# A change to a kernel

A Trainium2 kernel in raw Bass. Each change is traced through the code before it is run; then its result is given, and at the end why.

## The inputs

From the reference program:

~~~python
kernel_name = 'mk_seq_preln_d1_jaxref_r4_5c32e5'
_drawn_inputs = setup_inputs
def setup_inputs(seed: int=0):
    np.random.seed(seed)
    _w = jnp.asarray
    def _L0_attn_setup():
        import jax, jax.numpy as jnp
        import numpy as np
        B, T, D, C = (4, 2048, 256, 64)
        key = jax.random.key(seed)
        k1, k2, k3 = jax.random.split(key, 3)
        out = jax.random.normal(k1, (B, T, D), jnp.float32)
        W_write = jax.random.normal(k2, (D, D), jnp.float32) / np.float32(np.sqrt(D))
        W_read = jax.random.normal(k3, (D, D), jnp.float32) / np.float32(np.sqrt(D))
        decay = jnp.float32(4.6)
        log_alpha = jnp.log(jnp.float32(0.03))
        return {'out': out, 'W_write': W_write, 'W_read': W_read, 'decay': decay, 'log_alpha': log_alpha}
    _L0_attn_in = _L0_attn_setup()
    def _L0_ffn_setup():
        import jax, jax.numpy as jnp
        import numpy as np
        HID = 256
        INTER = 1024
        RDIM = 128
        HEADS = 4
        NUM_EXPERTS = 4096
        NUM_KEYS = 128
        TOPK = 8
        B, T = (2, 512)
        key = jax.random.key(seed)
        ks = jax.random.split(key, 8)
        s = lambda fan_in: 1.0 / np.sqrt(fan_in)
        return {'hidden_states': jax.random.normal(ks[0], (B, T, HID), jnp.float32), 'Wq': jax.random.normal(ks[1], (HEADS * RDIM, HID), jnp.float32) * s(HID), 'keys': jax.random.normal(ks[2], (HEADS, NUM_KEYS, 2, RDIM // 2), jnp.float32) * s(RDIM // 2), 'down_embed': jax.random.normal(ks[3], (NUM_EXPERTS, HID), jnp.float32) * 0.02, 'up_embed': jax.random.normal(ks[4], (NUM_EXPERTS, HID), jnp.float32) * 0.02, 'Wg': jax.random.normal(ks[5], (INTER, HID), jnp.float32) * s(HID), 'Wu': jax.random.normal(ks[6], (INTER, HID), jnp.float32) * s(HID), 'Wd': jax.random.normal(ks[7], (HID, INTER), jnp.float32) * s(INTER)}
    _L0_ffn_in = _L0_ffn_setup()
    _d = {'L0_attn_out': _L0_attn_in['out'], 'L0_attn_W_write': _L0_attn_in['W_write'], 'L0_attn_W_read': _L0_attn_in['W_read'], 'L0_attn_decay': _L0_attn_in['decay'], 'L0_attn_log_alpha': _L0_attn_in['log_alpha'], 'L0_ffn_Wq': _L0_ffn_in['Wq'], 'L0_ffn_keys': _L0_ffn_in['keys'], 'L0_ffn_down_embed': _L0_ffn_in['down_embed'], 'L0_ffn_up_embed': _L0_ffn_in['up_embed'], 'L0_ffn_Wg': _L0_ffn_in['Wg'], 'L0_ffn_Wu': _L0_ffn_in['Wu'], 'L0_ffn_Wd': _L0_ffn_in['Wd']}
    _x0 = _d['L0_attn_out']
    _d['L0_attn_out'] = jax.random.normal(jax.random.fold_in(jax.random.key(seed), 1), (8, 512, 256), dtype=_x0.dtype)
    del _x0
    return _d
def setup_inputs(seed=0):
    import zlib
    import numpy as np
    out = dict(_drawn_inputs(seed))
    spreads = {}
    factors = {'L0_ffn_Wq': 8.0, 'L0_ffn_keys': 8.0, 'L0_ffn_down_embed': 8.0, 'L0_ffn_up_embed': 8.0}
    for name, (base, spread) in spreads.items():
        noise = np.random.default_rng([zlib.crc32(name.encode()), seed]).standard_normal(out[name].shape)
        drawn = base * np.exp(spread * noise) if base else spread * noise
        out[name] = jnp.asarray(drawn.astype(out[name].dtype))
    for name, factor in factors.items():
        out[name] = (out[name] * factor).astype(out[name].dtype)
    return out
~~~

## The kernel

This version passes the check below. Parts that the changes do not touch are left out, as marked.

~~~python
from contextlib import ExitStack
import concourse.bass as bass
from concourse import mybir
ALU = mybir.AluOpType
ACT = mybir.ActivationFunctionType
F32, F16, I32, U32 = mybir.dt.float32, mybir.dt.float16, mybir.dt.int32, mybir.dt.uint32
AX_X = mybir.AxisListType.X
P = 128
NB, T, D = 8, 512, 256
NQ = T // P
KC = D // P
INTER, NIC = 1024, 1024 // P
HEADS, NK, TOPK, HALF = 4, 128, 8, 64
PAIRS = HEADS * TOPK
NE = 4096
# ... lines 16 to 19 left out
X_SCALE = 2.0 ** 10
W_SCALE = 2.0 ** 14
P_SCALE = 2.0 ** 12
RSQRT_SEED = 0x5F3759DF
EXPONENT = 0x7F800000
PIECE = 2048
NPIECE = 2 * KC * NE // PIECE
HALVES = ((0, 0), (0, 1), (1, 0))
def dense_kernel(nc, x, wwrite, wreadT, decay, log_alpha, wq, keys, emb, wg, wu, wd,
                 ident_d, diffs_d, causal_d, iota_d, rank_d, qmask_d, x2_d, tab_d, x1_d, out):
    ctx = ExitStack()
    with ctx:
        ARENA = 36400
        arena = ctx.enter_context(nc.sbuf_tensor("arena", [P, ARENA], F32))
# ... lines 34 to 41 left out
        def sem(name):
            if name not in sems:
                sems[name] = ctx.enter_context(nc.semaphore(name))
            return sems[name]
# ... lines 46 to 59 left out
        raw_gu = e.take(2 * KC * INTER)
        raw_wd = e.take(NIC * D)
        kf32 = e.take(KC * 2 * HEADS * NK)
# ... lines 63 to 68 left out
        max_piece = e.take(PIECE)
        a = Region(arena)
        xin = a.take(NQ * D).rearrange("p (q d) -> p q d", q=NQ)
        xhat = a.take(NQ * D).rearrange("p (q d) -> p q d", q=NQ)
        xT = a.take(KC * (T + 2)).rearrange("p (k t) -> p k t", k=KC)
        v_sb = a.take(NQ * D).rearrange("p (q d) -> p q d", q=NQ)
        split_piece = arena[:, 0:2 * PIECE].rearrange("p (n c) -> p n c", n=2)
# ... lines 76 to 84 left out
        wgu_s = a.take(4 * KC * INTER, F16).rearrange("p (s g k n) -> p s g k n", s=2, g=2, k=KC)
        wd_s = a.take(2 * NIC * D, F16).rearrange("p (s c d) -> p s c d", s=2, c=NIC)
        kf_s = a.take(2 * KC * 2 * HEADS * NK, F16).rearrange("p (s k n) -> p s k n", s=2, k=KC)
        sim = a.take(NQ * 8 * NK).rearrange("p (q g k) -> p q g k", q=NQ, g=8)
        h_s = a.take(2 * NIC * T, F16).rearrange("p (s c t) -> p s c t", s=2, c=NIC)
        gate = a.take(2 * T).rearrange("p (n t) -> p n t", n=2)
        h32 = a.take(2 * T).rearrange("p (n t) -> p n t", n=2)
# ... lines 92 to 118 left out
        x2_sb = c.take(2 * 2 * KC * TH, F16).rearrange("p (n s k t) -> p n s k t", n=2, s=2, k=KC)
# ... lines 120 to 122 left out
        def col(n, k=1):
            return scal[:, n:n + k]
        KF, WG, WU, WD_, DN, UP = range(6)
        mx, mxr, pw, rp, ws = (8 * n for n in range(5))
        SIM_OUT, GATE_IN, H_SCALE, MLP_OUT, Z_IN, PROB, EXP_OUT = range(40, 47)
        DEC, LA, NEG, POS, NAB, EXPN, LNN, LOGG, ALPHA = range(48, 57)
        def embs_part(m):
            down = down_s[:, m].rearrange("p k e -> p (k e)")
            upp = up_s[:, m].rearrange("p i d -> p (i d)")
            half = NPIECE // 2
            def piece(n):
# ... lines 134 to 139 stand in the diff
        x1_q = x1_d.rearrange("b (q t) d -> b t q d", t=P)
        def at(v, b):
            return v[bass.ds(b, 1)]
        block = ctx.enter_context(nc.Block())
        @block.sync
        def _(sp):
            def load_x(b):
                sp.dma_start(xin, at(x_q, b).rearrange("o t q d -> (o t) q d")).then_inc(sem("x_in"), 16)
            load_x(0)
            for dst, src in ((ident[:, :], ident_d), (ww_sb, wwrite.rearrange("(k p) d -> p k d", p=P)),
# ... lines 150 to 152 left out
                sp.dma_start(dst, src).then_inc(sem("const_in"), 16)
            sp.dma_start(wq_sb, wq.rearrange("(g n) d -> n g d", n=HALF)).then_inc(sem("wq_in"), 16)
            sp.dma_start(keys_sb, keys).then_inc(sem("wq_in"), 16)
            sp.dma_start(raw_gu[:, 0:KC * INTER], wg).then_inc(sem("mlp_in"), 16)
            sp.dma_start(raw_gu[:, KC * INTER:2 * KC * INTER], wu).then_inc(sem("mlp_in"), 16)
            sp.dma_start(raw_wd, wd).then_inc(sem("mlp_in"), 16)
            sp.dma_start(max_piece, emb[:, 0:PIECE]).then_inc(sem("piece_in"), 16)
            def prefetch(b):
                sp.wait_ge(sem("xin_used"), b + 1)
                load_x(b + 1)
# ... lines 163 to 171 stand in the diff
                    sp.dma_start(tab_d[bass.ds(b, 1), h].rearrange("o p n t -> (o p) n t"),
# ... lines 173 to 194 stand in the diff
            sp.wait_ge(sem("first_done"), 4)
            def load_tile(b, h):
                src = x2_d[bass.ds(b, 1)].rearrange("o p s k (q t) -> (o p) (s k q) t", q=NQ)[:, :, h * TQ:(h + 1) * TQ]
                sp.dma_start(x2_sb[:, h].rearrange("p s k (q t) -> p (s k q) t", q=NQ), src).then_inc(sem(f"x2_in{h}"), 16)
            def load_tab(b, h):
                sp.dma_start(tab_sb[:, h], tab_d[bass.ds(b, 1), h].rearrange("o p n t -> (o p) n t")).then_inc(sem(f"tab_in{h}"), 16)
            def rows(v, b, h, q):
                return v[bass.ds(b, 1), q * P + h * TQ:q * P + (h + 1) * TQ].rearrange("o t d -> (o t) d")
            def load_res(b, h):
                for q in range(NQ):
                    sp.dma_start(res[(q % 2) * TQ:(q % 2 + 1) * TQ, h, q // 2], rows(x1_d, b, h, q)).then_inc(sem(f"res_in{h}"), 16)
            def store(b, h):
                sp.wait_ge(sem("fin"), 4 * b + 2 * h + 2)
                for q in range(NQ):
                    sp.dma_start(rows(out, b, h, q), fin[(q % 2) * TQ:(q % 2 + 1) * TQ, h, q // 2]).then_inc(sem(f"stored{h}"), 16)
# ... lines 210 to 233 left out
        def _(pe):
# ... lines 235 to 255 left out
            def t1(b):
                transpose_rows(xhat, b, 0, "xhat", "t1_full")
            def values_scores(b):
# ... lines 259 to 273 left out
            def reads(b):
# ... lines 275 to 283 left out
            def t2(b):
                transpose_rows(x2n, b, 5, "x2n", "t2_full")
            def similarities(b):
                pe.wait_ge(sem("x2_lo"), 2 * b + 2)
                for q in range(NQ):
                    for n in range(2):
                        pe.wait_ge(sem(f"sim_free{n}"), (6 - n) * b + q)
                        last = three(bank[2 + n][:, :], lambda s, k: x2s[:, s, k, q * P:(q + 1) * P],
                                     lambda s, k: kf_s[:, s, k, n * 512:(n + 1) * 512])
                        last.then_inc(sem("sim_full"), 1)
            def three(dst, stat, mov, ks=KC):
# ... lines 295 to 300 left out
            def mlp_up(b, c):
                pe.wait_ge(sem(f"mlp_free{c % 2}"), 4 * b + c // 2)
                for g in range(2):
                    last = three(bank[4 + 2 * (c % 2) + g][:, :], lambda s, k: wgu_s[:, s, g, k, c * P:(c + 1) * P],
                                 lambda s, k: x2s[:, s, k])
                last.then_inc(sem("gu_full"), 1)
# ... lines 307 to 322 stand in the diff
            pe.wait_ge(sem("wc"), 1)
            t1(0)
# ... lines 325 to 351 stand in the diff
            pe.wait_ge(sem("first_done"), 4)
            def z(b, h, s):
                pe.wait_ge(sem(f"z_free{s % 2}"), 16 * b + 8 * h + s // 2)
# ... lines 355 to 385 left out
            def tile(b, h, rest):
                for s in range(16):
                    n, m = divmod(s + 2, 16)
                    if n <= rest:
                        z(*after(b, h, n), m)
                    if n + 1 <= rest:
                        scatter(*after(b, h, n + 1), m)
                    up(b, h, s)
            for s in range(18):
# ... lines 395 to 401 stand in the diff
            tile(NB - 1, 1, 0)
        @block.scalar
        def _(act):
            def copy(dst, src, scale=1.0):
                return act.activation(dst, src, ACT.Copy, scale=scale)
# ... lines 407 to 413 left out
            copy(wc.rearrange("p k d -> p (k d)"), bank[0][:, :], col(ALPHA)).then_inc(sem("wc"), 1)
            act.wait_ge(sem("scal_chain"), 4)
            act.activation(decay_tab, diffs, ACT.Exp, scale=col(LOGG)).then_inc(sem("act_scal"), 1)
            def xT_out(b):
                for k in range(KC):
                    act.wait_ge(sem("t1_full"), 2 * b + k + 1)
                    copy(xT[:, k, 1:1 + T], bank[k][:, :]).then_inc(sem("xT"), 1)
                    act.wait_ge(sem("xT"), 2 * b + k + 1)
                    act.sem_inc(sem(f"att_free{k}"), 1)
            def v_out(b):
                for n in range(2):
                    act.wait_ge(sem("v_full"), 2 * b + n + 1)
                    copy(v_sb[:, 2 * n:2 * n + 2].rearrange("p q d -> p (q d)"), bank[n][:, :]).then_inc(sem("v"), 1)
                    act.wait_ge(sem("v"), 2 * b + n + 1)
                    act.sem_inc(sem(f"att_free{n}"), 1)
            def x2_hi(b):
                act.wait_ge(sem("x2_out"), 16 * b)
                for k in range(KC):
                    act.wait_ge(sem("t2_full"), 2 * b + k + 1)
                    act.activation(x2s[:, 0, k], bank[k][:, :], ACT.Copy, scale=X_SCALE).then_inc(sem("x2_hi"), 1)
            def sim_out(b, q):
                for n in range(2):
                    act.wait_ge(sem("sim_full"), 8 * b + 2 * q + n + 1)
                    if n == 0 and q == 0:
                        act.wait_ge(sem("topped"), NQ * b)
                    copy(sim[:, q, 4 * n:4 * n + 4].rearrange("p g k -> p (g k)"), bank[2 + n][:, :],
                         col(SIM_OUT)).then_inc(sem("sim"), 1)
                    act.wait_ge(sem("sim"), 8 * b + 2 * q + n + 1)
                    act.sem_inc(sem(f"sim_free{n}"), 1)
            def silu_gate(b, c):
                act.wait_ge(sem("gu_full"), NIC * b + c + 1)
                act.wait_ge(sem(f"mlp_free{c % 2}"), 4 * b + c // 2)
                act.activation(gate[:, c % 2], bank[4 + 2 * (c % 2)][:, :], ACT.Silu, scale=col(GATE_IN)).then_inc(sem("gate"), 1)
            def h_hi(b, c):
                act.wait_ge(sem("h32"), NIC * b + c + 1)
                act.wait_ge(sem("down_full"), 2 * b)
                copy(h_s[:, 0, c], h32[:, c % 2]).then_inc(sem("h_hi"), 1)
            def exp_scores(b):
                act.wait_ge(sem("esub"), b + 1)
                act.activation(esub, esub, ACT.Exp).then_inc(sem("exped"), 1)
            def tab_hi(b):
                act.wait_ge(sem("tab_full"), b + 1)
                act.wait_ge(sem("tab_out"), 32 * b)
                act.activation(tab16[:, 0:2], bank[2][:, 0:2 * P].rearrange("p (n h t) -> p n h t", n=2, h=2),
                               ACT.Copy).then_inc(sem("tab_ij"), 1)
                act.activation(tab16[:, 2], bank[2][:, 2 * P:3 * P].rearrange("p (h t) -> p h t", h=2),
                               ACT.Copy, scale=P_SCALE).then_inc(sem("tab_hi"), 1)
            act.wait_ge(sem("kf_full"), 1)
            for k in range(4):
                copy(kf32[:, k * 512:(k + 1) * 512], bank[4 + k][:, :]).then_inc(sem("kf32"), 1)
            xT_out(0)
# ... lines 465 to 506 stand in the diff
            def silu_of(b, h, s):
                act.wait_ge(sem("z"), 32 * b + 16 * h + s + 1)
                act.wait_ge(sem(f"s_free{s % 2}"), 16 * b + 8 * h + s // 2)
                act.activation(silu_z[:, s % 2], bank[s % 2][:, :], ACT.Silu, scale=col(Z_IN)).then_inc(sem(f"z_free{s % 2}"), 1)
            def g_hi(b, h, s):
# ... lines 512 to 514 left out
                copy(g_s[:, s % 2, 0].rearrange("p i t -> p (i t)"), g32[:, s % 2]).then_inc(sem("g_hi"), 1)
            def p_out(b, h, s):
# ... lines 517 to 519 left out
                act.activation(p_sb[:, h, :, :, 4 * s:4 * s + 4], bank[2 + s % 2][:, :].rearrange("p (t q i) -> p i q t", t=4, q=NQ),
                               ACT.Copy, scale=col(PROB)).then_inc(sem(f"p_free{s % 2}"), 1)
# ... lines 522 to 531 left out
            for s in range(18):
                p_out(*after(0, 0, s // 16), s % 16)
# ... lines 534 to 540 stand in the diff
            tile(NB - 1, 1, 0)
        @block.vector
        def _(dve):
            def chained(name, base=0):
                count = [0]
                def link(ins):
                    count[0] += 1
                    ins.then_inc(sem(name), 1)
                    dve.wait_ge(sem(name), base + count[0])
                return link
            def split(dst, src, scale, hi):
                return dve.scalar_tensor_tensor(dst, src, scale, hi, ALU.mult, ALU.subtract)
            def step_past():
                dve.sem_inc(sem("dve_steps"), 1)
            def rsqrt(link):
                link(dve.tensor_scalar(ve, mv[:, :, 1], EPS, None, ALU.add))
                link(dve.tensor_scalar(nh, ve, -0.5, None, ALU.mult))
                link(dve.tensor_scalar(r0.bitcast(I32), ve.bitcast(I32), 1, None, ALU.arith_shift_right))
                link(dve.tensor_scalar(r1.bitcast(I32), r0.bitcast(I32), -1.0, float(RSQRT_SEED), ALU.mult, ALU.add))
# ... lines 560 to 567 left out
            def normalise(dst, src, link, done):
# ... lines 569 to 576 left out
                for q in range(NQ):
                    last = dve.tensor_scalar(dst[:, q], src[:, q], mv[:, q, 0:1], r[:, q:q + 1], ALU.subtract, ALU.mult)
                last.then_inc(sem(done), 1)
            LN_LINKS = 2 + 4 + 9
            def ln1(b):
                link = chained("ln1_chain", LN_LINKS * b)
                dve.wait_ge(sem("x_in"), 16 * b + 16)
# ... lines 584 to 591 stand in the diff
                    dve.wait_ge(sem("s_full"), NQ * b + s + 1)
# ... lines 593 to 599 stand in the diff
                for n in range(2):
                    dve.wait_ge(sem("r_full"), 2 * b + n + 1)
                    dve.tensor_tensor(x1[:, 2 * n:2 * n + 2].rearrange("p q d -> p (q d)"), bank[n][:, :],
                                      xin[:, 2 * n:2 * n + 2].rearrange("p q d -> p (q d)"), ALU.add).then_inc(sem("x1"), 1)
# ... lines 604 to 609 stand in the diff
            def x2_lo(b):
                for k in range(KC):
                    dve.wait_ge(sem("x2_hi"), 2 * b + k + 1)
                    split(x2s[:, 1, k], bank[k][:, :], X_SCALE, x2s[:, 0, k]).then_inc(sem("x2_lo"), 1)
                    dve.wait_ge(sem("x2_lo"), 2 * b + k + 1)
                    dve.sem_inc(sem(f"att_free{k}"), 1)
            def top8(b, q):
# ... lines 617 to 645 left out
            def ranks(b):
                dve.wait_ge(sem("probs"), b)
                dve.tensor_scalar(rank_of[0], besti, 3, None, ALU.logical_shift_right)
                dve.tensor_scalar(rank_of[1], besti, 7, None, ALU.bitwise_and).then_inc(sem("ranks"), 1)
                dve.wait_ge(sem("ranks"), b + 1)
# ... lines 651 to 658 left out
            def indices(b):
                dve.wait_ge(sem("picks"), b + 1)
                dve.wait_ge(sem("tab_full"), b)
                dve.wait_ge(sem("indices"), b)
                dve.tensor_scalar(past, pick[0], float(NI), float(P - 1), ALU.is_ge, ALU.mult).then_inc(sem("past"), 1)
                dve.tensor_scalar(table[:, 0], pick[0], float(NI - 1), None, ALU.min)
                dve.wait_ge(sem("past"), b + 1)
                dve.tensor_tensor(table[:, 1], pick[1], past, ALU.max).then_inc(sem("indices"), 1)
            def softmax(b):
                link = chained("softmax_chain", 2 * b)
# ... lines 669 to 671 left out
                link(dve.tensor_reduce(esum, e3, AX_X, ALU.add))
                link(dve.reciprocal(esum, esum))
                dve.tensor_tensor(table[:, 2, :].rearrange("p (g k) -> p g k", k=8), e3,
                                  esum.unsqueeze(2).to_broadcast([P, NQ * HEADS, 8]), ALU.mult).then_inc(sem("probs"), 1)
            def hidden(b, c):
                dve.wait_ge(sem("gate"), NIC * b + c + 1)
                dve.wait_ge(sem("h_lo"), NIC * b + max(c - 1, 0))
                dve.scalar_tensor_tensor(h32[:, c % 2], bank[5 + 2 * (c % 2)][:, :], col(H_SCALE), gate[:, c % 2],
# ... lines 680 to 688 stand in the diff
                for q in range(NQ):
                    dve.wait_ge(sem("down_full"), 2 * b + q // 2 + 1)
                    dve.scalar_tensor_tensor(x1m[:, q], bank[2 + q // 2][:, (q % 2) * D:(q % 2 + 1) * D], col(MLP_OUT),
                                             x1k[:, q], ALU.mult, ALU.add).then_inc(sem("x1m"), 1)
                    if q % 2:
                        dve.wait_ge(sem("x1m"), NQ * b + q + 1)
                        dve.sem_inc(sem(f"sim_free{q // 2}"), 1)
            def tab_lo(b):
                dve.wait_ge(sem("tab_hi"), b + 1)
                dve.wait_ge(sem("tab_ij"), b + 1)
                split(tab16[:, 3], bank[2][:, 2 * P:3 * P].rearrange("p (h t) -> p h t", h=2), P_SCALE,
                      tab16[:, 2]).then_inc(sem("tab_lo"), 1)
                dve.wait_ge(sem("tab_lo"), b + 1)
                dve.sem_inc(sem("sim_free0"), 1)
            dve.wait_ge(sem("const_in"), 160)
            dve.tensor_scalar(col(NEG), col(DEC), -1.0, None, ALU.mult).then_inc(sem("scal_chain"), 1)
# ... lines 705 to 708 left out
            ln1(0)
            dve.wait_ge(sem("act_scal"), 2)
            dve.wait_ge(sem("scal_chain"), 3)
            dve.scalar_tensor_tensor(col(LOGG), col(POS), -1.0, col(LNN), ALU.mult, ALU.subtract).then_inc(sem("scal_chain"), 1)
            dve.wait_ge(sem("act_scal"), 4)
            dve.tensor_tensor(decay_tab, decay_tab, causal, ALU.mult).then_inc(sem("decay_tab"), 1)
# ... lines 715 to 717 left out
            for n, v in ((WG, raw_gu[:, 0:KC * INTER]), (WU, raw_gu[:, KC * INTER:]), (WD_, raw_wd)):
                dve.tensor_reduce(col(mx + n), v, AX_X, ALU.max, apply_absolute_value=True).then_inc(sem("w_max"), 1)
            dve.wait_ge(sem("kf32"), 4)
            dve.tensor_reduce(col(mx + KF), kf32, AX_X, ALU.max, apply_absolute_value=True).then_inc(sem("w_max"), 1)
            def scales(first, n, link):
                link(dve.tensor_scalar(col(mxr + first, n), col(mxr + first, n), 1e-30, None, ALU.max))
# ... lines 724 to 731 stand in the diff
            link(dve.tensor_scalar(col(SIM_OUT), col(pw + KF), 1.0 / (X_SCALE * W_SCALE), None, ALU.mult))
            link(dve.tensor_scalar(col(GATE_IN), col(pw + WG), 1.0 / (X_SCALE * W_SCALE), None, ALU.mult))
            link(dve.tensor_scalar(col(H_SCALE), col(rp + WG), 1.0 / (8 * X_SCALE * W_SCALE), None, ALU.mult))
# ... lines 735 to 821 stand in the diff
                dve.wait_ge(sem(f"z_free{s % 2}"), 16 * b + 8 * h + s // 2 + 1)
                if not (isinstance(b, int) and b == h == s == 0):
# ... lines 824 to 827 left out
                dve.tensor_tensor(g32[:, s % 2].rearrange("p (i q t) -> p i q t", i=2, q=NQ),
                                  silu_z[:, s % 2].rearrange("p (i q t) -> p i q t", i=2, q=NQ),
                                  p_sb[:, h, 2 * s:2 * s + 2], ALU.mult).then_inc(sem(f"s_free{s % 2}"), 1)
                if s == 15:
                    dve.wait_ge(sem("s_free1"), 16 * b + 8 * h + 8)
                    dve.wait_ge(sem("s_free0"), 16 * b + 8 * h + 8)
                    dve.sem_inc(sem("p_used"), 1)
            def g_lo(b, h, s):
                dve.wait_ge(sem("g_hi"), 32 * b + 16 * h + s + 1)
                dve.tensor_tensor(g_s[:, s % 2, 1].rearrange("p i t -> p (i t)"), g32[:, s % 2],
                                  g_s[:, s % 2, 0].rearrange("p i t -> p (i t)"), ALU.subtract).then_inc(sem("g_lo"), 1)
            def build_a(b, h, c, step):
# ... lines 840 to 899 left out
            with dve.Fori(1, NB - 1) as b:
# ... lines 901 to 903 left out
            tile(NB - 1, 1, 0)
            finish(NB - 1, 1)
# ... lines 906 to 918 stand in the diff
                G = NQ * HEADS
                n = [0]
                def link(ins):
                    n[0] += 1
                    ins.then_inc(sem("sel_chain"), 1)
                    pool.wait_ge(sem("sel_chain"), SEL * b + n[0])
                for g in range(2):
                    link(pool.tensor_tensor(hit2, hit[g], topf[:, g].unsqueeze(2).to_broadcast([P, G, 8, 8]), ALU.mult))
                    link(pool.tensor_tensor(hit[g][:, :, :, 0:4], hit2[:, :, :, 0:4], hit2[:, :, :, 4:8], ALU.add))
                    link(pool.tensor_tensor(hit2[:, :, :, 0:2], hit[g][:, :, :, 0:2], hit[g][:, :, :, 2:4], ALU.add))
# ... lines 929 to 943 stand in the diff
            pool.wait_ge(sem("first_done"), 4)
            def differ_b(b, h, c):
# ... lines 946 to 949 left out
                pool.tensor_tensor(b_sb[:, c % 2], iota[:, :].unsqueeze(1).to_broadcast([P, 16, P]),
                                   tab_sb[:, h, 1, 16 * c:16 * c + 16].unsqueeze(2).to_broadcast([P, 16, P]),
                                   ALU.subtract).then_inc(sem("b_differ"), 1)
            for n in range(8):
                differ_b(0, n // 4, n % 4)
            with pool.Fori(1, NB) as b:
# ... lines 956 to 1000 left out
~~~

## The check

Each version is built for the chip and then run in the instruction-level simulator with its race detector on. The run must end, and the outputs must be finite and agree with the reference within bounds. A version can fail by a data race, a semaphore race, a deadlock, NaN or inf, wrong values, a read of memory that it has not written, or a refusal by the build. The simulator fills memory that was never written with NaN and refuses most reads of bytes that still belong to an earlier tile.

## Change 1, to the kernel above

~~~diff
--- before.py
+++ after.py
@@ -134,6 +134,9 @@
                 v = down if n < half else upp
                 return v[:, (n % half) * PIECE:(n % half + 1) * PIECE]
             return piece
+        def weight_parts(m):
+            return (kf_s[:, m].rearrange("p k n -> p (k n)"), wgu_s[:, m, 0].rearrange("p k n -> p (k n)"),
+                    wgu_s[:, m, 1].rearrange("p k n -> p (k n)"), wd_s[:, m].rearrange("p c d -> p (c d)"))
         def after(b, h, n):
             return b + (h + n) // 2, (h + n) % 2
         x_q = x.rearrange("b (q t) d -> b t q d", t=P)
@@ -163,9 +166,10 @@
             def store_x2(b):
                 sp.wait_ge(sem("x2_lo"), 2 * b + 2)
                 sp.dma_start(x2_d[bass.ds(b, 1)].rearrange("o p s k t -> (o p) s k t"), x2s).then_inc(sem("x2_out"), 16)
-            def store_ffn(b):
+            def store_rows(b):
                 sp.wait_ge(sem("x1m"), NQ * b + NQ)
                 sp.dma_start(at(x1_q, b).rearrange("o t q d -> (o t) q d"), x1m).then_inc(sem("x1_out"), 16)
+            def store_table(b):
                 sp.wait_ge(sem("tab_ij"), b + 1)
                 sp.wait_ge(sem("tab_lo"), b + 1)
                 for h in range(2):
@@ -173,22 +177,27 @@
                                  tab16[:, :, h]).then_inc(sem("tab_out"), 16)
             prefetch(0)
             store_x2(0)
-            def step(b, more):
+            def step(b, first, more):
                 sp.wait_ge(sem("piece_max"), b + 1)
                 sp.dma_start(max_piece, emb[:, bass.ds(b * PIECE + PIECE, PIECE)]).then_inc(sem("piece_in"), 16)
+                if not first:
+                    store_table(b - 1)
                 if more:
                     prefetch(b + 1)
                 store_x2(b + 1)
-                store_ffn(b)
-            with sp.Fori(0, NB - 2) as b:
-                step(b, True)
-            step(NB - 2, False)
+                store_rows(b)
+            step(0, True, True)
+            with sp.Fori(1, NB - 2) as b:
+                step(b, False, True)
+            step(NB - 2, False, False)
             sp.wait_ge(sem("attn_room_free"), 1)
             for n in range(NPIECE):
                 if n >= 2:
-                    sp.wait_ge(sem("emb_lo"), n - 1)
+                    sp.wait_ge(sem(f"emb_lo{n % 2}"), n // 2)
                 sp.dma_start(split_piece[:, n % 2], emb[:, n * PIECE:(n + 1) * PIECE]).then_inc(sem(f"split_in{n % 2}"), 16)
-            store_ffn(NB - 1)
+            store_table(NB - 2)
+            store_rows(NB - 1)
+            store_table(NB - 1)
             sp.wait_ge(sem("x2_out"), 16 * NB)
             sp.wait_ge(sem("x1_out"), 16 * NB)
             sp.wait_ge(sem("tab_out"), 2 * 16 * NB)
@@ -307,16 +316,16 @@
             def mlp_down(b):
                 pe.wait_ge(sem("h_lo"), NIC * b + NIC)
                 for n in range(2):
-                    pe.wait_ge(sem(f"sim_free{n}"), (6 - n) * b + 4)
+                    pe.wait_ge(sem(f"sim_free{n}"), (6 - n) * b + 5 - n)
                     for q in (2 * n, 2 * n + 1):
                         last = three(bank[2 + n][:, (q % 2) * D:(q % 2 + 1) * D],
                                      lambda s, k: h_s[:, s, k, q * P:(q + 1) * P],
                                      lambda s, k: wd_s[:, s, k, :], ks=NIC)
                     last.then_inc(sem("down_full"), 1)
-            def table_t(b):
+            def table_t(b, uses):
                 pe.wait_ge(sem("indices"), b + 1)
                 pe.wait_ge(sem("probs"), b + 1)
-                pe.wait_ge(sem("sim_free0"), 6 * b + 5)
+                pe.wait_ge(sem("sim_free0"), uses)
                 for n in range(3):
                     last = pe.transpose(bank[2][:, n * P:(n + 1) * P], table[:, n, :], ident[:, :])
                 last.then_inc(sem("tab_full"), 1)
@@ -325,27 +334,32 @@
             values_scores(0)
             reads(0)
             t2(0)
-            pe.wait_ge(sem("split_w"), 1)
-            with pe.Fori(0, NB - 1) as b:
+            pe.wait_ge(sem("kf_lo"), 1)
+            def sequence(b, first=False, last=False):
                 similarities(b)
-                t1(b + 1)
+                if not last:
+                    t1(b + 1)
+                if first:
+                    pe.wait_ge(sem("mlp_lo"), 3)
                 mlp_up(b, 0)
                 mlp_up(b, 1)
-                values_scores(b + 1)
+                if not first:
+                    table_t(b - 1, 6 * b + NQ)
+                if not last:
+                    values_scores(b + 1)
                 mlp_up(b, 2)
-                mlp_up(b, 3)
-                reads(b + 1)
-                for c in range(4, NIC):
+                if not last:
+                    reads(b + 1)
+                for c in range(3, NIC):
                     mlp_up(b, c)
-                t2(b + 1)
+                if not last:
+                    t2(b + 1)
                 mlp_down(b)
-                table_t(b)
-            b = NB - 1
-            similarities(b)
-            for c in range(NIC):
-                mlp_up(b, c)
-            mlp_down(b)
-            table_t(b)
+            sequence(0, first=True)
+            with pe.Fori(1, NB - 1) as b:
+                sequence(b)
+            sequence(NB - 1, last=True)
+            table_t(NB - 1, 6 * NB)
             pe.wait_ge(sem("tab_ij"), NB)
             pe.wait_ge(sem("tab_lo"), NB)
             pe.transpose(bank[3][:, 0:P], ident[:, :], ident[:, :]).then_inc(sem("first_done"), 1)
@@ -395,7 +409,9 @@
                 scatter(*after(0, 0, s // 16), s % 16)
             z(0, 0, 0)
             z(0, 0, 1)
-            with pe.Fori(0, NB - 1) as b:
+            tile(0, 0, 2)
+            tile(0, 1, 2)
+            with pe.Fori(1, NB - 1) as b:
                 tile(b, 0, 2)
                 tile(b, 1, 2)
             tile(NB - 1, 0, 1)
@@ -465,42 +481,67 @@
             v_out(0)
             act.wait_ge(sem("w_scales"), 1)
             act.wait_ge(sem("kf32"), 4)
-            copy(wgu_s[:, 0, 0].rearrange("p k n -> p (k n)"), raw_gu[:, 0:KC * INTER], col(ws + WG)).then_inc(sem("w_hi"), 1)
-            copy(wgu_s[:, 0, 1].rearrange("p k n -> p (k n)"), raw_gu[:, KC * INTER:], col(ws + WU)).then_inc(sem("w_hi"), 1)
-            copy(wd_s[:, 0].rearrange("p c d -> p (c d)"), raw_wd, col(ws + WD_)).then_inc(sem("w_hi"), 1)
-            copy(kf_s[:, 0].rearrange("p k n -> p (k n)"), kf32, col(ws + KF)).then_inc(sem("w_hi"), 1)
+            kp, gp, up_, dp = weight_parts(0)
+            copy(kp, kf32, col(ws + KF)).then_inc(sem("w_hi"), 1)
+            copy(gp, raw_gu[:, 0:KC * INTER], col(ws + WG)).then_inc(sem("w_hi"), 1)
+            copy(up_, raw_gu[:, KC * INTER:], col(ws + WU)).then_inc(sem("u_hi"), 1)
+            act.wait_ge(sem("u_hi"), 1)
+            copy(raw_gu[:, KC * INTER:], raw_gu[:, KC * INTER:], col(ws + WU)).then_inc(sem("u_hi"), 1)
             x2_hi(0)
-            with act.Fori(0, NB - 1) as b:
-                for q in range(NQ):
-                    sim_out(b, q)
-                xT_out(b + 1)
+            copy(dp, raw_wd, col(ws + WD_)).then_inc(sem("d_hi"), 1)
+            act.wait_ge(sem("d_hi"), 1)
+            copy(raw_wd, raw_wd, col(ws + WD_)).then_inc(sem("d_hi"), 1)
+            def sequence(b, first=False, last=False):
+                if not first:
+                    exp_scores(b - 1)
+                sim_out(b, 0)
+                sim_out(b, 1)
+                sim_out(b, 2)
+                sim_out(b, 3)
+                if not last:
+                    xT_out(b + 1)
                 silu_gate(b, 0)
                 silu_gate(b, 1)
                 h_hi(b, 0)
-                v_out(b + 1)
-                for c in range(2, NIC):
+                if not first:
+                    tab_hi(b - 1)
+                if not last:
+                    v_out(b + 1)
+                if last:
+                    emb_high(0)
+                silu_gate(b, 2)
+                h_hi(b, 1)
+                for c in range(3, NIC):
+                    if last:
+                        emb_high(c - 2)
+                        if c == 4:
+                            exp_scores(b)
                     silu_gate(b, c)
                     h_hi(b, c - 1)
                 h_hi(b, NIC - 1)
-                x2_hi(b + 1)
-                exp_scores(b)
-                tab_hi(b)
+                if not last:
+                    x2_hi(b + 1)
+            emb_hi = embs_part(0)
+            def emb_high(n):
+                scale = col(ws + (DN if n < NPIECE // 2 else UP))
+                if n == 0:
+                    act.wait_ge(sem("e_scales"), 1)
+                act.wait_ge(sem(f"split_in{n % 2}"), 16 * (n // 2 + 1))
+                if n % 2:
+                    copy(split_piece[:, 1], split_piece[:, 1], scale).then_inc(sem("scaled"), 1)
+                    act.wait_ge(sem("scaled"), n // 2 + 1)
+                    scale = 1.0
+                copy(emb_hi(n), split_piece[:, n % 2], scale).then_inc(sem(f"emb_hi{n % 2}"), 1)
+            sequence(0, first=True)
+            with act.Fori(1, NB - 1) as b:
+                sequence(b)
             b = NB - 1
-            for q in range(NQ):
-                sim_out(b, q)
-            silu_gate(b, 0)
-            for c in range(1, NIC):
-                silu_gate(b, c)
-                h_hi(b, c - 1)
-            h_hi(b, NIC - 1)
-            exp_scores(b)
-            emb_hi = embs_part(0)
-            act.wait_ge(sem("e_scales"), 1)
-            for n in range(NPIECE):
-                act.wait_ge(sem(f"split_in{n % 2}"), 16 * (n // 2 + 1))
-                copy(emb_hi(n), split_piece[:, n % 2], col(ws + (DN if n < NPIECE // 2 else UP))).then_inc(sem("emb_hi"), 1)
+            sequence(b, last=True)
+            for n in range(NIC - 2, NPIECE):
+                emb_high(n)
             tab_hi(b)
-            act.wait_ge(sem("emb_hi"), NPIECE)
+            act.wait_ge(sem("emb_hi0"), NPIECE // 2)
+            act.wait_ge(sem("emb_hi1"), NPIECE // 2)
             act.wait_ge(sem("tab_hi"), NB)
             act.activation(col(EXPN), col(NAB), ACT.Copy).then_inc(sem("first_done"), 1)
             act.wait_ge(sem("first_done"), 4)
@@ -534,7 +575,9 @@
             silu_of(0, 0, 0)
             silu_of(0, 0, 1)
             g_hi(0, 0, 0)
-            with act.Fori(0, NB - 1) as b:
+            tile(0, 0, 2)
+            tile(0, 1, 2)
+            with act.Fori(1, NB - 1) as b:
                 tile(b, 0, 2)
                 tile(b, 1, 2)
             tile(NB - 1, 0, 1)
@@ -584,8 +627,6 @@
                 dve.wait_ge(sem("t1_full"), 2 * b)
                 dve.wait_ge(sem("x2n"), b)
                 normalise(xhat, xin, link, "xhat")
-                dve.wait_ge(sem("xhat"), b + 1)
-                dve.tensor_tensor(xin, xin, xhat, ALU.add).then_inc(sem("xsum"), 1)
             def masks(b):
                 dve.wait_ge(sem("r_full"), 2 * b)
                 for s in range(NQ):
@@ -593,7 +634,7 @@
                     dve.tensor_tensor(att[s], bank[s % 2][:, 0:T - P * s], decay_tab[:, 0:T - P * s], ALU.mult).then_inc(sem("masked"), 1)
                     dve.wait_ge(sem("masked"), NQ * b + s + 1)
                     dve.sem_inc(sem(f"att_free{s % 2}"), 1)
-            def ln2(b):
+            def add_reads(b):
                 dve.wait_ge(sem("xsum"), b + 1)
                 dve.wait_ge(sem("x2n"), b)
                 dve.wait_ge(sem("x1_kept"), b)
@@ -604,6 +645,7 @@
                     dve.wait_ge(sem("x1"), 2 * b + n + 1)
                     dve.sem_inc(sem(f"att_free{n}"), 1)
                 dve.sem_inc(sem("xin_used"), 1)
+            def ln2(b):
                 link = chained("ln2_chain", LN_LINKS * b)
                 dve.wait_ge(sem("t2_full"), 2 * b)
                 normalise(x2n, x1, link, "x2n")
@@ -680,9 +722,6 @@
                                          ALU.mult, ALU.mult).then_inc(sem("h32"), 1)
                 dve.wait_ge(sem("h32"), NIC * b + c + 1)
                 dve.sem_inc(sem(f"mlp_free{c % 2}"), 1)
-            def h_lo(b, c):
-                dve.wait_ge(sem("h_hi"), NIC * b + c + 1)
-                dve.tensor_tensor(h_s[:, 1, c], h32[:, c % 2], h_s[:, 0, c], ALU.subtract).then_inc(sem("h_lo"), 1)
             def add_mlp(b):
                 dve.wait_ge(sem("x1_out"), 16 * b)
                 dve.wait_ge(sem("x1_kept"), b + 1)
@@ -724,8 +763,6 @@
                 link(dve.tensor_scalar(col(pw + first, n).bitcast(I32), col(mxr + first, n).bitcast(I32), EXPONENT, None, ALU.bitwise_and))
                 link(dve.reciprocal(col(rp + first, n), col(pw + first, n)))
                 link(dve.tensor_scalar(col(ws + first, n), col(rp + first, n), W_SCALE, None, ALU.mult))
-            masks(0)
-            ln2(0)
             link = chained("scale_chain")
             dve.wait_ge(sem("w_maxed"), 1)
             scales(0, 4, link)
@@ -735,87 +772,95 @@
             link(dve.tensor_tensor(col(MLP_OUT), col(pw + WG), col(pw + WU), ALU.mult))
             link(dve.scalar_tensor_tensor(col(MLP_OUT), col(MLP_OUT), 8 / W_SCALE, col(pw + WD_), ALU.mult, ALU.mult))
             dve.sem_inc(sem("w_scales"), 1)
-            dve.wait_ge(sem("w_hi"), 4)
-            link(split(wgu_s[:, 1, 0].rearrange("p k n -> p (k n)"), raw_gu[:, 0:KC * INTER], col(ws + WG),
-                       wgu_s[:, 0, 0].rearrange("p k n -> p (k n)")))
-            link(split(wgu_s[:, 1, 1].rearrange("p k n -> p (k n)"), raw_gu[:, KC * INTER:], col(ws + WU),
-                       wgu_s[:, 0, 1].rearrange("p k n -> p (k n)")))
-            link(split(wd_s[:, 1].rearrange("p c d -> p (c d)"), raw_wd, col(ws + WD_), wd_s[:, 0].rearrange("p c d -> p (c d)")))
-            link(split(kf_s[:, 1].rearrange("p k n -> p (k n)"), kf32, col(ws + KF), kf_s[:, 0].rearrange("p k n -> p (k n)")))
-            dve.sem_inc(sem("split_w"), 1)
+            masks(0)
+            (kh, gh, _, _), (kl, gl, _, _) = weight_parts(0), weight_parts(1)
+            dve.wait_ge(sem("w_hi"), 1)
+            split(kl, kf32, col(ws + KF), kh).then_inc(sem("kf_lo"), 1)
+            add_reads(0)
+            ln2(0)
+            x2_lo(0)
+            dve.wait_ge(sem("w_hi"), 2)
+            split(gl, raw_gu[:, 0:KC * INTER], col(ws + WG), gh).then_inc(sem("mlp_lo"), 1)
             dve.wait_ge(sem("piece_in"), 16)
             dve.tensor_reduce(col(mx + DN), max_piece, AX_X, ALU.max, apply_absolute_value=True).then_inc(sem("piece_max"), 1)
-            dve.wait_ge(sem("piece_max"), 1)
             dve.memset(col(mx + UP), 0.0).then_inc(sem("up_zero"), 1)
             dve.wait_ge(sem("up_zero"), 1)
-            x2_lo(0)
-            with dve.Fori(0, NB - 1) as b:
-                ln1(b + 1)
+            dve.wait_ge(sem("piece_max"), 1)
+            emb_hi, emb_lo = embs_part(0), embs_part(1)
+            def emb_low(n):
+                dve.wait_ge(sem("emb_hi0"), n // 2 + 1)
+                split(emb_lo(n), split_piece[:, 0], col(ws + (DN if n < NPIECE // 2 else UP)), emb_hi(n)).then_inc(sem("emb_lo0"), 1)
+            def sequence(b, first=False, last=False):
+                if not first:
+                    softmax(b - 1)
+                    indices(b - 1)
+                if not last:
+                    ln1(b + 1)
+                else:
+                    link = chained("scale2_chain")
+                    dve.wait_ge(sem("e_maxed"), 1)
+                    scales(DN, 2, link)
+                    link(dve.tensor_scalar(col(Z_IN), col(pw + DN), 1.0 / (X_SCALE * W_SCALE), None, ALU.mult))
+                    link(dve.tensor_scalar(col(PROB), col(rp + DN), 16 / P_SCALE, None, ALU.mult))
+                    link(dve.tensor_scalar(col(EXP_OUT), col(pw + DN), 1.0 / 16, None, ALU.mult))
+                    link(dve.scalar_tensor_tensor(col(EXP_OUT), col(EXP_OUT), 1.0 / W_SCALE, col(pw + UP), ALU.mult, ALU.mult))
+                    dve.sem_inc(sem("e_scales"), 1)
                 top8(b, 0)
                 hidden(b, 0)
                 hidden(b, 1)
-                h_lo(b, 0)
-                masks(b + 1)
+                if first:
+                    dve.wait_ge(sem("sim_free0"), NQ)
+                    dve.sem_inc(sem("sim_free0"), 1)
+                else:
+                    tab_lo(b - 1)
                 top8(b, 1)
+                if not last:
+                    masks(b + 1)
                 hidden(b, 2)
-                h_lo(b, 1)
+                top8(b, 2)
+                if not last:
+                    add_reads(b + 1)
+                else:
+                    top8(b, 3)
+                    ranks(b)
                 hidden(b, 3)
-                h_lo(b, 2)
-                ln2(b + 1)
+                if not last:
+                    ln2(b + 1)
+                else:
+                    emb_low(0)
                 hidden(b, 4)
-                h_lo(b, 3)
-                top8(b, 2)
+                if last:
+                    softmax(b)
+                    indices(b)
                 hidden(b, 5)
-                h_lo(b, 4)
-                top8(b, 3)
-                ranks(b)
+                if last:
+                    emb_low(2)
                 hidden(b, 6)
-                h_lo(b, 5)
                 hidden(b, 7)
-                h_lo(b, 6)
-                h_lo(b, 7)
-                x2_lo(b + 1)
-                dve.wait_ge(sem("piece_in"), 16 * b + 32)
-                dve.tensor_reduce(col(58), max_piece, AX_X, ALU.max, apply_absolute_value=True).then_inc(sem("piece_max"), 1)
-                dve.wait_ge(sem("piece_max"), b + 2)
-                dve.wait_ge(sem("mx_chain"), b)
-                dve.tensor_tensor(col(mx + DN), col(mx + DN), col(58), ALU.max).then_inc(sem("mx_chain"), 1)
-                softmax(b)
-                indices(b)
+                if last:
+                    emb_low(4)
+                else:
+                    x2_lo(b + 1)
+                    top8(b, 3)
+                    ranks(b)
+                    dve.wait_ge(sem("piece_in"), 16 * b + 32)
+                    dve.wait_ge(sem("mx_chain"), b)
+                    dve.tensor_reduce(col(58), max_piece, AX_X, ALU.max, apply_absolute_value=True).then_inc(sem("piece_max"), 1)
+                    dve.wait_ge(sem("piece_max"), b + 2)
+                    dve.tensor_tensor(col(mx + DN), col(mx + DN), col(58), ALU.max).then_inc(sem("mx_chain"), 1)
+                if last:
+                    emb_low(6)
                 add_mlp(b)
-                tab_lo(b)
-            b = NB - 1
+            sequence(0, first=True)
+            with dve.Fori(1, NB - 1) as b:
+                sequence(b)
             dve.wait_ge(sem("t2_full"), 2 * NB)
             dve.wait_ge(sem("mx_chain"), NB - 1)
             dve.sem_inc(sem("e_max"), 1)
             dve.sem_inc(sem("attn_room_free"), 1)
-            for q in range(NQ):
-                top8(b, q)
-                hidden(b, q)
-                if q:
-                    h_lo(b, q - 1)
-            ranks(b)
-            for c in range(4, NIC):
-                hidden(b, c)
-                h_lo(b, c - 1)
-            h_lo(b, NIC - 1)
-            link = chained("scale2_chain")
-            dve.wait_ge(sem("e_maxed"), 1)
-            scales(DN, 2, link)
-            link(dve.tensor_scalar(col(Z_IN), col(pw + DN), 1.0 / (X_SCALE * W_SCALE), None, ALU.mult))
-            link(dve.tensor_scalar(col(PROB), col(rp + DN), 16 / P_SCALE, None, ALU.mult))
-            link(dve.tensor_scalar(col(EXP_OUT), col(pw + DN), 1.0 / 16, None, ALU.mult))
-            link(dve.scalar_tensor_tensor(col(EXP_OUT), col(EXP_OUT), 1.0 / W_SCALE, col(pw + UP), ALU.mult, ALU.mult))
-            dve.sem_inc(sem("e_scales"), 1)
-            softmax(b)
-            indices(b)
-            hi, lo = embs_part(0), embs_part(1)
-            for n in range(NPIECE):
-                dve.wait_ge(sem("emb_hi"), n + 1)
-                split(lo(n), split_piece[:, n % 2], col(ws + (DN if n < NPIECE // 2 else UP)), hi(n)).then_inc(sem("emb_lo"), 1)
-            add_mlp(b)
-            tab_lo(b)
-            dve.wait_ge(sem("emb_lo"), NPIECE)
+            sequence(NB - 1, last=True)
+            tab_lo(NB - 1)
+            dve.wait_ge(sem("emb_lo0"), NPIECE // 2)
             dve.memset(col(59), 0.0).then_inc(sem("first_done"), 1)
             dve.wait_ge(sem("first_done"), 4)
             def product(b, h, s):
@@ -906,13 +951,27 @@
         @block.gpsimd
         def _(pool):
             MAX = bass.bass_isa.ReduceOp.max
+            pool.wait_ge(sem("xhat"), 1)
+            pool.tensor_tensor(xin, xin, xhat, ALU.add).then_inc(sem("xsum"), 1)
             pool.wait_ge(sem("w_max"), 4)
             pool.partition_all_reduce(col(mxr, 4), col(mx, 4), P, MAX).then_inc(sem("w_maxed"), 1)
+            _, _, uh, dh = weight_parts(0)
+            _, _, ul, dl = weight_parts(1)
+            pool.wait_ge(sem("u_hi"), 2)
+            pool.tensor_tensor(ul, raw_gu[:, KC * INTER:], uh, ALU.subtract).then_inc(sem("mlp_lo"), 1)
+            pool.wait_ge(sem("d_hi"), 2)
+            pool.tensor_tensor(dl, raw_wd, dh, ALU.subtract).then_inc(sem("mlp_lo"), 1)
+            def residual(b):
+                pool.wait_ge(sem("xhat"), b + 1)
+                pool.tensor_tensor(xin, xin, xhat, ALU.add).then_inc(sem("xsum"), 1)
             def keep(b):
                 pool.wait_ge(sem("x1"), 2 * b + 2)
                 pool.wait_ge(sem("x1m"), NQ * b)
                 pool.sem_inc(sem("pool_steps"), 1)
                 pool.tensor_copy(x1k, x1).then_inc(sem("x1_kept"), 1)
+            def h_lo(b, c):
+                pool.wait_ge(sem("h_hi"), NIC * b + c + 1)
+                pool.tensor_tensor(h_s[:, 1, c], h32[:, c % 2], h_s[:, 0, c], ALU.subtract).then_inc(sem("h_lo"), 1)
             def select(b):
                 pool.wait_ge(sem("hit"), 3 * b + 3)
                 pool.wait_ge(sem("indices"), b)
@@ -929,15 +988,36 @@
                     link(pool.tensor_tensor(pick[g].rearrange("p (g k) -> p g k", k=8), hit2[:, :, :, 0], hit2[:, :, :, 1], ALU.add))
                 pool.sem_inc(sem("picks"), 1)
             SEL = 8
-            with pool.Fori(0, NB - 1) as b:
+            emb_hi, emb_lo = embs_part(0), embs_part(1)
+            def emb_low(n):
+                pool.wait_ge(sem("emb_hi1"), n // 2 + 1)
+                pool.tensor_tensor(emb_lo(n), split_piece[:, 1], emb_hi(n), ALU.subtract).then_inc(sem("emb_lo1"), 1)
+            def sequence(b, first=False, last=False):
                 keep(b)
-                select(b)
-            keep(NB - 1)
+                if not last:
+                    residual(b + 1)
+                for c in range(3):
+                    h_lo(b, c)
+                if last:
+                    select(b)
+                for c in range(3, NIC):
+                    h_lo(b, c)
+                    if last and c % 2:
+                        emb_low(c - 2)
+                if not last:
+                    select(b)
+                else:
+                    emb_low(7)
+            sequence(0, first=True)
+            with pool.Fori(1, NB - 1) as b:
+                sequence(b)
             pool.wait_ge(sem("e_max"), 1)
             pool.partition_all_reduce(col(mxr + DN, 2), col(mx + DN, 2), P, MAX).then_inc(sem("e_red"), 1)
             pool.wait_ge(sem("e_red"), 1)
             pool.tensor_copy(col(mxr + UP), col(mxr + DN)).then_inc(sem("e_maxed"), 1)
-            select(NB - 1)
+            sequence(NB - 1, last=True)
+            pool.wait_ge(sem("emb_lo1"), NPIECE // 2)
+            pool.wait_ge(sem("h_lo"), NIC * NB)
             pool.wait_ge(sem("picks"), NB)
             pool.wait_ge(sem("x1_kept"), NB)
             pool.memset(col(60), 0.0).then_inc(sem("first_done"), 1)
~~~

### Trace

**1. Hunks in order.**
- Host: `weight_parts(m)` gives flat views of `kf_s`, `wgu_s`, `wd_s`.
- SP: `store_ffn` becomes `store_rows` and `store_table`; the table store runs one step late. Piece reloads wait on `emb_lo0`/`emb_lo1`. Step 0 is peeled.
- PE: `mlp_down` waits `sim_free{n}` at `(6-n)*b+5-n`; `table_t(b-1)` moves into sequence b; new gates `kf_lo`, `mlp_lo`.
- PE and ACT second phase: the b = 0 tiles are peeled.
- ACT: weight copies reordered; `raw_gu` (up half) and `raw_wd` scaled in place; `exp_scores`/`tab_hi` delayed; `emb_high` interleaved in the last sequence.
- DVE: xin+xhat and `h_lo` removed; `add_reads` separated from `ln2`; `softmax`, `indices`, `tab_lo` delayed; even `emb_low` pieces.
- Pool: takes residual, up and down low halves, `h_lo`, odd `emb_low` pieces.

**2. Prologue: is there a cycle?** DVE runs `masks(0)` only after `w_scales`. That needs `w_maxed`, hence four `w_max` and `xhat` 1, and `ln1(0)` is earlier on DVE. ACT supplies `kf32`, `xT_out(0)` and `v_out(0)` before its own `w_scales` wait. Next DVE needs `w_hi` 1, the first ACT copy. `add_reads(0)` needs `xsum` 1, Pool's first instruction. ACT's `x2_hi(0)` needs t2(0), after `ln2(0)`. Every wait points to earlier work.

**3. Weight halves.** ACT writes `up_` from raw data, waits `u_hi` 1, then scales `raw_gu` in place; Pool waits `u_hi` 2 before `ul = raw - uh`. Likewise `d_hi`. The DVE maxima precede `w_scales`, so the in-place writes cannot disturb them. The DVE split reads only the unscaled gate half. PE's `pe.wait_ge(sem("mlp_lo"), 3)` needs all three increments in the program, so their order is irrelevant, and each covers its high half. The Pool operands are SBUF, FP32 and FP16, with no PSUM, which the Trainium skill's GPSIMD page forbids.

**4. xin and xhat on Pool.** `residual(b+1)` waits `xhat` b+2, the increment on the last normalise instruction. `add_reads(b+1)` waits `xsum` b+2 before reading xin, then signals `xin_used`; only then does SP reload. The next `ln1` rewrites xhat after DVE itself passed that `xsum` wait, so Pool's read of xhat is finished too.

**5. `sim_free` arithmetic.** b = 0: four from `sim_out`, one from DVE after `sim_free0 >= 4`, giving 5 for `mlp_down(0)` n=0; `add_mlp` makes 6. For n=1: 4, the wait is 4, then 5. b = 1: similarities wait 6+q, `table_t(0, 10)` follows four outs, `tab_lo(0)` makes 11 = 6+5, `add_mlp` 12. b = 7: 46, 47, 48; the final `table_t(7, 48)` matches. The DVE dummy cannot fire early, and ACT cannot supply a fifth count before PE passes 6. Bank 2 passes from sim reads to transposes to down products with a wait each time.

**6. A middle trip, b = 3.** DVE: softmax(2) needs `exped` 3, ACT's first item. indices(2) needs `picks` 3, from `select(2)` at Pool's previous end. ln1(4) lets PE run t1(4). PE does mlp_up 0 and 1, then table_t(2), which DVE fed already. ACT: xT_out(4), silu 0 and 1, h_hi 0 (hidden 0 is ready), then tab_hi(2). That needs `tab_out` 64, from SP's `store_table(1)` in step 2, which precedes anything depending on sequence 3. DVE's tab_lo(2) follows; v_out(4) allows masks(4). mlp_up 2 needs only hidden 0, reads(4) need the masks, and add_reads(4) comes after hidden 2. No backward edge appears.

**7. `h_lo` on Pool.** hidden(b,c) waits `NIC*b + max(c-1,0)`. For c = 2 this is 8b+1, so `h32[0]` has been read by h_lo 0, itself after h_hi 0. For c = 0 it is 8b, all of the previous batch. Pool reaches h_lo after keep(b), whose `x1m` wait belongs to the previous sequence, and select(b) comes after all eight except in the last trip. GPSIMD cores are not barriered between instructions, but these write disjoint bytes and consumers wait on completion.

**8. The last sequence, the densest spot.** SP starts pieces after `attn_room_free`. `split_piece` covers 4096 words: xin, xhat, xT and all but the last four words of v_sb; `t2_full` 16 and `xsum` retire those readers.
- ACT emb_high 0, silu 2, emb_high 1, silu 3, h_hi 2.
- DVE top8 3 and ranks come before hidden 3; Pool's select needs those and indices(6), which DVE ran at the start of this sequence.
- emb_low(0) after hidden 3 releases piece 2; emb_high 2 follows, then exp_scores, silu 4, h_hi 3.
- Pool h_lo 3, emb_low(1) release piece 3; ACT emb_high 3, silu 5.
- DVE hidden 5, emb_low(2) release piece 4; emb_high 4, silu 6, h_hi 5; Pool h_lo 5, emb_low(3) release piece 5; emb_high 5, silu 7.
- DVE emb_low(4) after hidden 7, Pool emb_low(5) after h_lo 7: pieces 6 and 7.

Then `store_table(6)` brings `tab_out` to 224, what tab_hi(7) waits for. The chain finishes.

**9. Could exp_scores(7) block?** It precedes silu 4, while softmax(7) follows hidden 4, which needs silu 4. If softmax wrote `esub`, this would deadlock. Its printed chain base is `2 * b`, and its two links are the reduce and the reciprocal. ranks waits `probs` b, the guard for overwriting something softmax read. That points to `esub` being written by ranks or top8, both before hidden 3. The writer itself is in left-out lines.

**10. Embedding writes moved earlier.** emb_high(0) now runs after `e_scales`, while Pool's keep(7) has moved behind `e_maxed`. Were x1 under the embedding area, that read would race. The placement of x1 and `down_s` is left out, so no fault can be shown. The raw weights are read by Pool before `e_maxed`, and max_piece is retired by `mx_chain` 7, so those overlaps would be ordered.

**11. Other reuse.** Odd pieces are scaled in place after `split_in1`, then `scaled`, then the high copy; Pool waits `emb_hi1`, SP waits `emb_lo1`. The table rewrite by softmax(b-1) follows DVE's own tab_lo(b-2), hence `tab_full`. x2_hi(b+1) follows t2 on PE, after every mlp_up, and `x2_out`. The sim rewrite waits `topped`, now from the late top8(b,3). `first_done` still gets four, with DVE and Pool covering both low halves. The peeled tiles carry the same indices.

**12. Weighing.** No printed line shows a fault. The riskiest new access is Pool's in-place xin add, closed by `dve.wait_ge(sem("xsum"), b + 1)`. Remaining doubt lies in the unseen `esub` writer and the layout. The forecast is a pass.

Verdict before the run: it passes the check (chance of passing: 77 in 100).

### Result

The version passed the check.

## Why change 1 passed

A near version deadlocked:

~~~text
DeadlockException: Deadlock detected!
simulate(): machine quiescent with 11 timeline(s) still parked — deadlock:
  Core 0: DVE waits for ACT, ACT waits for PE, PE waits for DVE.
  The program has branches, so an instruction said to be still to come may never run.
  Core 0: DVE is stuck at I-7630 (EventSemaphore, just before kernel.py:595): tab_hi (Sem184) is 7 and must be >= 8. ACT I-5415 (Activation, kernel.py:475) would add 1, but comes 2 instructions after I-5413, where ACT is stuck.
[cut]
~~~

From that version to this one:

~~~diff
--- before.py
+++ after.py
@@ -323,8 +323,8 @@
                                      lambda s, k: wd_s[:, s, k, :], ks=NIC)
                     last.then_inc(sem("down_full"), 1)
-            def table_t(b):
+            def table_t(b, uses):
                 pe.wait_ge(sem("indices"), b + 1)
                 pe.wait_ge(sem("probs"), b + 1)
-                pe.wait_ge(sem("sim_free0"), 6 * b + 10)
+                pe.wait_ge(sem("sim_free0"), uses)
                 for n in range(3):
                     last = pe.transpose(bank[2][:, n * P:(n + 1) * P], table[:, n, :], ident[:, :])
@@ -345,5 +345,5 @@
                 mlp_up(b, 1)
                 if not first:
-                    table_t(b - 1)
+                    table_t(b - 1, 6 * b + NQ)
                 if not last:
                     values_scores(b + 1)
@@ -360,5 +360,5 @@
                 sequence(b)
             sequence(NB - 1, last=True)
-            table_t(NB - 1)
+            table_t(NB - 1, 6 * NB)
             pe.wait_ge(sem("tab_ij"), NB)
             pe.wait_ge(sem("tab_lo"), NB)
~~~

The easiest place to break was the count on `sim_free0`, because `table_t` is now called at two different points of the sequence. Inside sequence b, `table_t(b - 1, 6 * b + NQ)` asks for the earlier 6b increments plus this batch's four from `sim_out`. Only afterwards do `tab_lo(b - 1)` and `add_mlp(b)` each add one.

The last call has no similarities after it. By then `sim_free0` has 32 from `sim_out`, one from the first-trip `sem_inc`, seven from `tab_lo(0)` to `tab_lo(6)` and eight from `add_mlp`: 48, exactly `6 * NB`.

The near version used one formula, `6 * b + 10`. For `table_t(b - 1)` it equals 6b + 4 and works; for `table_t(NB - 1)` it asks for 52. PE stops there, so ACT likely stands at its `tab_full` wait in `tab_hi(7)`. The message names the next link: DVE in `tab_lo(7)`, where `tab_hi` "is 7 and must be >= 8". Its own `sim_free0` increment, which would only make 49, lies behind that wait.

The deciding rule comes from the code: a wait's value must be reachable by increments that do not themselves lie behind it.

On a chip. No chip run of this version is shown, and a pass in the simulator leaves that open.

The trace in hindsight. The forecast was right, and step 5 decided it: it counted 46, 47, 48 for the last batch and matched the final `table_t` at 48. That is the very count the near version missed.



Step 9 inferred the writer of `esub` from chain counts and the `probs` wait, and step 10 left the placement of x1 open; both rested on left-out lines. The pass settles, for the simulator, that neither the early `exp_scores` nor the later `keep` breaks this version.

To carry over. When a call is moved to a different point of a pipelined sequence and also kept once after the loop, recount its semaphore threshold separately at each call site, the last one included, against the increments that can arrive before it.
